# A change to a kernel

A Trainium2 kernel in raw Bass. Each change is traced through the code before it is run; then its result is given, and at the end why.

## The inputs

From the reference program:

~~~python
kernel_name = 'mk_adj_resnorm_d2_adj_r2_90cfc2'
~~~

The reference program's inputs, by name, type and shape:

~~~text
x: float32 [4096, 128]
adj: float32 [4096, 4096]
L0_gnn_x2: float32 [4096, 128]
L0_gnn_eps1: float32 [1]
L0_gnn_eps2: float32 [1]
L0_gnn_W1: float32 [3, 128, 128]
L0_gnn_b1: float32 [3, 128]
L0_gnn_W2: float32 [3, 128, 128]
L0_gnn_b2: float32 [3, 128]
L0_gnn_Wm: float32 [128, 256]
L0_gnn_bm: float32 [128]
L1_gnn_gcn_w: float32 [128, 128]
L1_gnn_gcn_b: float32 [128]
L1_gnn_ln_g: float32 [128]
L1_gnn_ln_b: float32 [128]
L1_gnn_w_in: float32 [128, 512]
L1_gnn_conv_w: float32 [256, 4]
L1_gnn_conv_b: float32 [256]
L1_gnn_w_xp: float32 [256, 40]
L1_gnn_w_dt: float32 [8, 256]
L1_gnn_b_dt: float32 [256]
L1_gnn_A_log: float32 [256, 16]
L1_gnn_D_skip: float32 [256]
L1_gnn_w_out: float32 [256, 128]
~~~

## The kernel

This version passes the check below. Parts that the changes do not touch are left out, as marked.

~~~python
from contextlib import ExitStack
import concourse.bass as bass
from concourse import mybir
F32 = mybir.dt.float32
F32R = mybir.dt.float32r
ALU = mybir.AluOpType
ACT = mybir.ActivationFunctionType
P = 128
N = 4096
D = 128
TILE = 512
TILES = N // TILE
KB = N // P
CH = 4
CHUNKS = KB // CH
CHC = CH * TILE
Q = 4
GROUPS = TILE // 32
RG = TILE // P
LAYERS = 3
DI = 256
H = 2
S = 16
R = 8
TAPS = 4
EPS = 1e-5
def wait(eng, sem, value):
    if not isinstance(value, int) or value > 0:
        eng.wait_ge(sem, value)
AT = dict(pool_rs=5, pool_tail_rs=13, dve_dt=14, act_hn=5, act_hT=6, act_silu=11, act_bc=13,
# ... lines 31 to 33 left out
FILL = (1, 1, 6, 1, 0, 0, 0, 9, 8)
CONV = (0, 0, 0, 0, 0, 0, 0, 4, 4, 0, 0, 0, 0, 0, 0, 0)
PLAN = (2, 4, 1, 2, 3, 3, 3, 0, 0, 0, 0, 2, 3, 3, 3, 3)
AHEAD = sum(PLAN[AT['pe_gcn']:])
C_IN_O = (0, 2, 4, 6)
POOL = (1, 2, 3, 4, 5, 6, 7, 9, 11, 13, 15)
IN_BANK = (1, 2, 3, 4, 5, 6)
CARRIED = tuple(k for k in range(S) if k not in IN_BANK)
B_LOADS = ((1, 2), (3, 4), (5, 6), (7, 9), (11, 13), (15,))
B_LOAD_AT = {3: 2, 5: 3, 8: 4, 11: 5}
POOL_AFTER = {n: 2 if n <= 7 else 3 for n in POOL}
SUM_AFTER = 3
LATE = (S - 2, S - 1)
def gnn_mamba(nc, x, adj, x2, eps1, eps2, W1, b1, W2, b2, Wm, bm, gcn_w, gcn_b, ln_g, ln_b, w_in, conv_w,
              conv_b, w_xp, w_dt, b_dt, A_log, D_skip, w_out, out):
    POOL_B = POOL
    ctx = ExitStack()
    with ctx:
        def sem(name):
            return ctx.enter_context(nc.semaphore(name))
        def sb(name, shape, dt=F32, stack=ctx):
            return stack.enter_context(nc.sbuf_tensor(name, shape, dt))
        adjT = nc.dram_tensor("adjT", ((TILES - 1) * CHUNKS * P, CHC), F32, kind="Internal").ap()
        b_dram = nc.dram_tensor("b_dram", (2 * S, TILE), F32, kind="Internal").ap()
        mid = nc.dram_tensor("mid", (N, D), F32, kind="Internal").ap()
# ... lines 59 to 98 left out
        A = ExitStack()
# ... lines 100 to 103 left out
        NROWS = 4
# ... lines 105 to 115 left out
        B = ExitStack()
        NADJ = 4
# ... lines 118 to 132 left out
        NDA, NPR, NHS = 4, 4, 4
        LAG = 4
# ... lines 135 to 146 left out
        yT = ctx.enter_context(nc.psum_tensor("yT", [P, 2 * TILE], F32))
        turned0 = at + adjc + at
        bank = [yT[:, 0:TILE], yT[:, TILE:]]
        bank += [ctx.enter_context(nc.psum_tensor(f"bank{i}", [P, TILE], F32)) for i in range(2, 8)]
# ... lines 151 to 153 left out
        accB, M0, M1 = bank[7], bank[2], bank[3]
        O = bank[4][:, :].rearrange("p (g d) -> p g d", g=RG)
# ... lines 156 to 159 left out
        XP = 4
# ... lines 161 to 190 left out
        conv_summed, z_product = sem("conv_summed"), sem("z_product")
        u_ready, gate_ready = sem("u_ready"), sem("gate_ready")
        bcdt_product, bcdt_high, bcdt_low = sem("bcdt_product"), sem("bcdt_high"), sem("bcdt_low")
        dt_product = sem("dt_product")
        sp_abs_relu = sem("sp_abs_relu")
        sp_exp, sp_one_plus, sp_log = sem("sp_exp"), sem("sp_one_plus"), sem("sp_log")
        sp_error, sp_corrected, dt_ready = sem("sp_error"), sem("sp_corrected"), sem("dt_ready")
        dtu_ready = sem("dtu_ready")
        B_spread, C_spread = sem("B_spread"), sem("C_spread")
# ... lines 200 to 202 left out
        half_scanned = sem("half_scanned")
        dA_ready, start_set = sem("dA_ready"), sem("start_set")
        dBu_by_dve, dBu_by_pool = sem("dBu_by_dve"), sem("dBu_by_pool")
        scanned, state_kept = sem("scanned"), sem("state_kept")
        C_multiplied, summed = sem("C_multiplied"), sem("summed")
        skip_ready, y_turned, y_ready = sem("skip_ready"), sem("y_turned"), sem("y_ready")
        y_gated, projected = sem("y_gated"), sem("projected")
        last_summed = sem("last_summed")
        last_gated, last_projected = sem("last_gated"), sem("last_projected")
        o_mean, o_squares, o_var_eps, o_inv_dev = sem("o_mean"), sem("o_squares"), sem("o_var_eps"), sem("o_inv_dev")
        o_stats, o_mean_var = sem("o_stats"), sem("o_mean_var")
        o_mean_scaled, o_normed = sem("o_mean_scaled"), sem("o_normed")
        out_stored = sem("out_stored")
        last_stored = [sem(f"last_stored{k}") for k in range(2)]
        zeroed, selectors_ready, w_dt_parts = sem("zeroed"), sem("selectors_ready"), sem("w_dt_parts")
        WLOADS = 32
        XB = KB // XP
        def nB(n):
            return sum(1 for k in POOL_B if k < n)
        NPB = len(POOL_B)
        NVB = S - NPB
        turns = {5: [("B", 0), ("C", 1), ("C", 3), ("C", 5), ("C", 7), ("C", 8), ("B", 12), ("C", 11), ("C", 12), ("C", 14)],
                 6: [("B", 8), ("B", 10), ("C", 9), ("C", 10), ("B", 14), ("C", 13), ("C", 15)]}
        bank_of = {it: k for k in turns for it in turns[k]}
        dA_bank = {1: M1, 2: bank[6], 3: M1, 4: bank[6], 5: bank[6], 6: bank[6]}
        def spread_bank(kind, n):
            return bank[4] if kind == "C" and n in C_IN_O else bank[bank_of[kind, n]]
        def dve_slot(n, par):
            return (n - nB(n) + NVB * par) % 2
        def pool_slot(n, par):
            return (nB(n) + NPB * par) % 2
        def dBu(n, par):
            return dBuP[pool_slot(n, par)] if n in POOL_B else dBuV[dve_slot(n, par)]
        LAST = TILES - 1
        last_dA = ((M0, M1), (bank[7], bank[6]))
        in_bank5 = [k for k in range(S - 1) if k not in C_IN_O]
        def last_spread(n):
            return bank[4] if n in C_IN_O else M0 if n == S - 1 else bank[5]
        def last_B(n):
            i = n - 1 if n < 5 else n - 5
            return (b_sb[i // 2] if n < 5 else adjc[i // CH])[:, i % (2 if n < 5 else CH):i % (2 if n < 5 else CH) + 1, :]
        def last_dBu(n):
            return (dBuV[1], dBuP[1], dBuV[0], dBuP[0])[n % 4]
        def wait_low(eng, it, c):
            if c < 0:
                it, c = it - 1, c + CHUNKS
            if isinstance(it, int) and it <= 0:
                wait(eng, chunk_low, c + 1 if it == 0 else 0)
            elif c == 0:
                eng.wait_ge(low_by_pool, it)
            else:
                eng.wait_ge(chunk_low, (CHUNKS - 1) * it + c + 1)
        def stage_a_over(eng):
            eng.wait_ge(engines_through, 3)
            eng.wait_ge(ax1_summed, 1)
        block = ctx.enter_context(nc.Block())
        def load_rows(eng, quads, it, c):
            for q in quads:
                src = adj[bass.ds(it * TILE, TILE), TILE * c + P * q:TILE * c + P * q + P].rearrange("(g i) c -> i g c", g=GROUPS)
                eng.dma_start(rows[c % NROWS][32 * q:32 * q + 32, :, :], src).then_inc(rows_in[c % NROWS], 16)
        def load_x(eng, src, k, part):
            tiles = slice(XB // CH * part, XB // CH * (part + 1))
            eng.dma_start(xs[k][:, XB * part:XB * (part + 1), :].rearrange("p (t m) d -> p t (m d)", m=CH),
                          src.rearrange("(t p m) d -> p t (m d)", p=P, m=CH)[:, tiles]).then_inc(x_in[2 * part + k], 16)
        @block.sync
        def _(sp):
# ... lines 269 to 274 left out
            def stage_a(it, store):
                for c in range(CHUNKS):
                    sp.wait_ge(chunk_turned, CHUNKS * it + c + 1)
                    if store:
                        sp.dma_start(adjT[bass.ds(((it - 1) * CHUNKS + c) * P, P), :],
                                     at[c % 2][:, :, :].rearrange("p m t -> p (m t)")).then_inc(chunk_stored[c % 2], 16)
                    after = it + (c + NROWS) // CHUNKS
                    load_rows(sp, (0, 1), 0 if isinstance(after, int) and after == TILES else after, (c + NROWS) % CHUNKS)
                    if not store and c in (0, 2):
                        load_x(sp, x, 0, 2 + c // 2)
# ... lines 285 to 296 left out
            def load_adj(a, chunks):
                for c in chunks:
                    if isinstance(a, int) and a == 1 and c < NADJ:
                        sp.wait_ge(chunk_multiplied, CHUNKS * TILES + c + 3)
                    wait(sp, adjT_multiplied, CHUNKS * (a - 1) + c - NADJ + 1)
                    sp.dma_start(adjc[c % NADJ][:, :, :].rearrange("p m t -> p (m t)"),
                                 adjT[bass.ds(((a - 1) * CHUNKS + c) * P, P), :]).then_inc(adjT_in[c % NADJ], 16)
            def load_res(b, par):
                wait(sp, projected, b - 1)
                sp.dma_start(res[par][:, :, :], mid[bass.ds(b * TILE, TILE), :].rearrange("(g p) d -> p g d", g=RG))\
                    .then_inc(x1_tile_in[par], 16)
            def store(b):
                sp.wait_ge(o_normed, RG * (b + 1))
                sp.dma_start(out[bass.ds(b * TILE, TILE), :].rearrange("(g p) d -> p g d", g=RG), o_n[:, :, :])\
                    .then_inc(out_stored, 16)
            def window(b, par, tail, adj_):
                load_res(b, par)
                if adj_:
                    load_adj(b + 2, range(CHUNKS))
                if tail:
                    store(b - 1)
# ... lines 318 to 333 left out
        def _(pool):
# ... lines 335 to 338 left out
            def load(dst, src):
                loads.append(dst)
                pool.dma_start(dst, src).then_inc(weights_in, 16)
# ... lines 342 to 370 left out
            def x_lo(part):
                blocks = slice(XB * part, XB * (part + 1))
                for k in range(2):
                    pool.wait_ge(x_high, 2 * part + k + 1)
                    pool.wait_ge(chunk_low, 2 * part - 1 + k)
                    nc.gpsimd.tensor_tensor(xl[k][:, blocks, :], xs[k][:, blocks, :], xh[k][:, blocks, :], ALU.subtract)\
                        .then_inc(x_low_by_pool, 1)
# ... lines 378 to 393 left out
            def load_res(it, par):
                pool.dma_start(res[par][:, :, :], x[bass.ds(it * TILE, TILE), :].rearrange("(g p) d -> p g d", g=RG))\
                    .then_inc(x_tile_in, 16)
            def norm(it):
                pool.wait_ge(a_var_eps, it + 1)
                nc.gpsimd.tensor_tensor(rs[:, :], ve[:, :], neg_half[:, :], ALU.pow).then_inc(a_inv_dev, 1)
                pool.wait_ge(a_inv_dev, it + 1)
                nc.gpsimd.tensor_tensor(nb[:, :], mr[:, :], rs[:, :], ALU.mult).then_inc(a_mean_scaled, 1)
                pool.wait_ge(x1_normed, RG * (it + 1))
                pool.dma_start(mid[bass.ds(it * TILE, TILE), :].rearrange("(g p) d -> p g d", g=RG), xn[:, :, :])\
                    .then_inc(x1_stored, 16)
                pool.wait_ge(x1_stored, 16 * it + 16)
                pool.dma_start(xm[:, bass.ds(it * CH, CH), :].rearrange("p m d -> p (m d)"),
                               mid[bass.ds(it * TILE, TILE), :].rearrange("(p m) d -> p (m d)", m=CH)).then_inc(x1_in, 16)
            def low_first(it):
                n = CHUNKS * it
                pool.wait_ge(chunk_high, n + 1)
                pool.wait_ge(chunk_multiplied, n - 1)
                nc.gpsimd.tensor_tensor(al[0][:, :], at[0][:, :, :].rearrange("p m t -> p (m t)"), ah[0][:, :], ALU.subtract)\
                    .then_inc(low_by_pool, 1)
# ... lines 414 to 430 left out
            def front_rs(a):
                pool.wait_ge(f_var_eps, a + 1)
                nc.gpsimd.tensor_tensor(rs[:, :], ve[:, :], neg_half[:, :], ALU.pow).then_inc(f_inv_dev, 1)
                pool.wait_ge(f_inv_dev, a + 1)
                nc.gpsimd.tensor_tensor(nb[:, :], mr[:, :], rs[:, :], ALU.mult).then_inc(f_mean_scaled, 1)
            def tail_rs(b):
                pool.wait_ge(o_var_eps, b + 1)
                nc.gpsimd.tensor_tensor(rs2[:, :], ve2[:, :], neg_half[:, :], ALU.pow).then_inc(o_inv_dev, 1)
                pool.wait_ge(o_inv_dev, b + 1)
                nc.gpsimd.tensor_tensor(nb2[:, :], mr2[:, :], rs2[:, :], ALU.mult).then_inc(o_mean_scaled, 1)
            def window(b, par, tail, front):
                for n in range(S):
                    if n in POOL_B:
# ... lines 444 to 454 left out
            def window_last():
                for n in range(1, S):
                    if n < 5:
                        pool.wait_ge(b_in[(n - 1) // 2], 16 * (len(B_LOADS) // 2 * LAST + 1))
                    else:
                        pool.wait_ge(last_b_in[(n - 5) // CH], 16)
                    pool.wait_ge(dtu_ready, LAST + 1)
                    pool.wait_ge(scanned, S * LAST + n - 3)
                    nc.gpsimd.tensor_tensor(last_dBu(n)[:, :, 1:], dtu[1][:, :, :], last_B(n).to_broadcast([P, H, TILE]),
                                            ALU.mult).then_inc(dBu_by_pool, 1)
                    if n == AT['pool_tail_rs']:
                        tail_rs(LAST - 1)
# ... lines 467 to 479 left out
        def _(act):
# ... lines 481 to 484 left out
            def x_hi(part):
                blocks = slice(XB * part, XB * (part + 1))
                for k in range(2):
                    act.wait_ge(x_in[2 * part + k], 16)
                    nc.scalar.activation(xh[k][:, blocks, :], xs[k][:, blocks, :], ACT.Copy).then_inc(x_high, 1)
            def hi(it, c):
                n = CHUNKS * it + c
                act.wait_ge(chunk_turned, n + 1)
                wait(act, chunk_multiplied, n - 1)
                nc.scalar.activation(ah[c % 2][:, :], at[c % 2][:, :, :].rearrange("p m t -> p (m t)"), ACT.Copy)\
                    .then_inc(chunk_high, 1)
            def first(it):
                for k in range(2):
                    act.wait_ge(ax_summed[k], it + 1)
                    nc.scalar.activation(hid[k][0][:, :], acc[k][:, :], ACT.Identity, scale=eps_sb[:, k:k + 1])\
                        .then_inc(layer_in[k], 1)
            def layer(it, l):
                for k in range(2):
                    act.wait_ge(layer_product, 2 * (LAYERS * it + l) + k + 1)
                    nc.scalar.activation(hid[k][l + 1][:, :], lay[k][:, :], ACT.Relu, bias=bias_sb[:, k, l:l + 1])\
                        .then_inc(layer_out, 1)
            def norm_apply(it):
                act.wait_ge(a_mean_scaled, it + 1)
                wait(act, x1_stored, 16 * it)
                for q in range(RG):
                    nc.scalar.activation(xn[:, q, :], ysum[:, q, :], ACT.Identity, bias=nb[:, q:q + 1], scale=rs[:, q:q + 1])\
                        .then_inc(x1_normed, 1)
# ... lines 512 to 561 left out
            def front_ax(a):
                act.wait_ge(ax1_summed, a + 1)
                wait(act, gcn_product, a)
                nc.scalar.activation(axT[:, :], accB[:, :], ACT.Copy).then_inc(ax1_ready, 1)
            def front_relu(a):
                act.wait_ge(gcn_product, a + 1)
                nc.scalar.activation(gT[:, :], M0[:, :], ACT.Relu, bias=gcn_b_sb[:, :]).then_inc(gcn_relu, 1)
            def front_stats(a):
                act.wait_ge(g_turned, a + 1)
# ... lines 571 to 581 left out
            def front_hn(a):
                act.wait_ge(f_mean_scaled, a + 1)
                wait(act, h_turned, a)
                for q in range(RG):
                    nc.scalar.activation(hn[:, q, :], M0g[:, q, :], ACT.Identity, bias=nb[:, q:q + 1],
                                         scale=rs[:, q:q + 1]).then_inc(f_normed, 1)
            def front_hT(a):
                act.wait_ge(h_turned, a + 1)
                wait(act, z_product, H * a)
                nc.scalar.activation(hT[:, 0:TAPS - 1], hT[:, TILE:TILE + TAPS - 1], ACT.Copy).then_inc(history_kept, 1)
                act.wait_ge(history_kept, a + 1)
                nc.scalar.activation(hT[:, TAPS - 1:], M1[:, :], ACT.Identity, bias=ln_b_sb[:, :], scale=ln_g_sb[:, :])\
                    .then_inc(h_ready, 1)
            def front_silu(a, par):
                front_u(a, par)
                front_gate(a, par)
            def front_u(a, par):
                wait(act, y_gated, a - 1)
                for h, m in enumerate((M0, M1)):
                    act.wait_ge(conv_summed, H * a + h + 1)
                    nc.scalar.activation(u[par][:, h, :], m[:, :], ACT.Silu, bias=conv_b_sb[:, h:h + 1]).then_inc(u_ready, 1)
            def front_gate(a, par):
                for h, m in enumerate((M0, M1)):
                    act.wait_ge(z_product, H * a + h + 1)
                    nc.scalar.activation(sz[par][:, 2 * h:2 * h + 2, :].rearrange("p q d -> p (q d)"), m[:, :], ACT.Silu)\
                        .then_inc(gate_ready, 1)
                act.preload_act_table_set("natural_log_exp_and_others")
            def front_bc(a, par, m=M0):
                act.wait_ge(bcdt_product, a + 1)
                wait(act, C_spread, S * (a - 1))
                nc.scalar.activation(bc[par][:, :], m[:, :], ACT.Copy).then_inc(bcdt_high, 1)
                nc.scalar.activation(b_rows[:, :], m[0:S, :], ACT.Copy).then_inc(b_rows_ready, 1)
                act.wait_ge(b_rows_ready, a + 1)
                act.dma_start(b_dram[S * par:S * par + S, :], b_rows[:, :]).then_inc(b_stored, 16)
            def front_sp(a, par, step, ms=(M1, M0)):
                if step == 0:
                    act.wait_ge(dt_product, H * (a + 1))
                    wait(act, dt_ready, a)
                    for h, m in enumerate(ms):
                        nc.scalar.activation(sp_a[:, h, :], m[:, :], ACT.Abs, bias=b_dt_sb[:, h:h + 1]).then_inc(sp_abs_relu, 1)
                        nc.scalar.activation(sp_r[:, h, :], m[:, :], ACT.Relu, bias=b_dt_sb[:, h:h + 1]).then_inc(sp_abs_relu, 1)
                else:
                    act.wait_ge(sp_abs_relu, 4 * a + 4)
                    nc.scalar.activation(sp_a[:, :, :], sp_a[:, :, :], ACT.Exp, scale=-1.0).then_inc(sp_exp, 1)
                    act.wait_ge(sp_exp, a + 1)
# ... lines 627 to 629 left out
            def skip_term(b, par):
                wait(act, summed, S * (b - 1) + 1)
                for h in range(H):
                    nc.scalar.activation(skip[:, h, :], u[par][:, h, :], ACT.Copy, scale=D_sb[:, h:h + 1])\
                        .then_inc(skip_ready, 1)
            def tail_copy(b):
                for h in range(H):
                    act.wait_ge(y_turned, H * b + h + 1)
                    if h == 0:
                        wait(act, projected, b)
                    nc.scalar.activation(y[:, h, :], bank[h], ACT.Copy).then_inc(y_ready, 1)
            def load_B(b, par, load):
                if load == 0:
                    act.wait_ge(b_stored, 16 * (b + 1))
                wait(act, dBu_by_pool, NPB * b + (2 * load - 2 if load > 1 else load - 1))
                states = B_LOADS[load]
                k = states[0]
                rows_ = b_dram[S * par:S * par + S, :]
                if states[-1] - k == 2:
                    rows_ = rows_.rearrange("(k two) t -> two k t", two=2)[1][k // 2:k // 2 + 2, :]
                else:
                    rows_ = rows_[k:k + len(states), :]
                act.dma_start(b_sb[load % 2][:, 0:len(states), :], rows_.partition_broadcast(P)).then_inc(b_in[load % 2], 16)
            def load_B_rest():
                act.wait_ge(adjT_multiplied, CHUNKS * LAST)
                for j in range(3):
                    many = min(CH, S - 5 - CH * j)
                    act.dma_start(adjc[j][:, 0:many, :], b_dram[S + 5 + CH * j:S + 5 + CH * j + many, :].partition_broadcast(P))\
                        .then_inc(last_b_in[j], 16)
            def window_last():
                for n in range(S):
                    k = n - LAG
                    if k < 0:
                        act.wait_ge(scanned, S * LAST + k + 1)
                        nc.scalar.activation(state[:, k % S, :], hs[k % NHS][:, :, TILE], ACT.Copy)\
                            .then_inc(state_kept, 1)
                    if n == 0:
                        act.wait_ge(dt_ready, LAST + 1)
                    elif n == 1:
                        act.wait_ge(C_multiplied, S * LAST)
                    else:
                        act.wait_ge(scanned, S * LAST + n - 1)
                    for h in range(H):
                        nc.scalar.activation(last_dA[n % 2][h][:, :], dt_[1][:, h, :], ACT.Exp, scale=A_sb[:, h, n:n + 1])\
                            .then_inc(dA_ready, 1)
                    if n == AT['act_skip']:
                        skip_term(LAST, 1)
                    if n == 3:
                        tail_copy(LAST - 1)
                    if n == AT['act_ts']:
                        tail_stats(LAST - 1)
                    if n == AT['act_tail']:
                        tail_norm(LAST - 1)
            def window(b, par, tail, front):
                for n in range(S):
                    k = n - LAG
                    if k >= 0 or tail:
                        act.wait_ge(scanned, S * b + k + 1)
                        nc.scalar.activation(state[:, k % S, :], hs[k % NHS][:, :, TILE], ACT.Copy)\
                            .then_inc(state_kept, 1)
                    if n < S:
                        if n == 0:
                            act.wait_ge(dt_ready, b + 1)
                        wait(act, scanned, S * b + n - NDA + 1)
                        if n == 2:
                            wait(act, C_multiplied, S * b)
                        elif n == 3:
                            act.wait_ge(half_scanned, len(IN_BANK) * b + 1)
# ... lines 698 to 703 left out
                    for k in range(first, S if n == S - 1 else min(first + 1, S - 1)):
                        if k not in CARRIED:
                            continue
                        same = [j for j in range(-S, k) if (j % S in POOL_B) == (k in POOL_B)]
# ... lines 708 to 758 left out
            def tail_norm(b):
                act.wait_ge(o_mean_scaled, b + 1)
                wait(act, out_stored, 16 * b)
                for q in range(RG):
                    nc.scalar.activation(o_n[:, q, :], O[:, q, :], ACT.Identity, bias=nb2[:, q:q + 1],
                                         scale=rs2[:, q:q + 1]).then_inc(o_normed, 1)
# ... lines 765 to 796 left out
        def _(dve):
            def x_lo(part):
                blocks = slice(XB * part, XB * (part + 1))
                for k in range(2):
                    dve.wait_ge(x_high, 2 * part + k + 1)
                    nc.vector.tensor_tensor(xl[k][:, blocks, :], xs[k][:, blocks, :], xh[k][:, blocks, :], ALU.subtract)\
                        .then_inc(x_low, 1)
# ... lines 804 to 820 left out
            def lo(it, c):
                n = CHUNKS * it + c
                dve.wait_ge(chunk_high, n + 1)
                wait(dve, chunk_multiplied, n - 1)
                nc.vector.tensor_tensor(al[c % 2][:, :], at[c % 2][:, :, :].rearrange("p m t -> p (m t)"),
                                        ah[c % 2][:, :], ALU.subtract).then_inc(chunk_low, 1)
# ... lines 827 to 867 left out
            def weights_kept():
                for k in range(2):
                    dve.wait_ge(weights_turned, 4 * (k + 1))
                    nc.vector.tensor_copy(w_T[:, 4 * k:4 * k + 4, :].rearrange("p a b -> p (a b)"), bank[5 + k][:, :])\
                        .then_inc(weights_T_ready, 1)
# ... lines 873 to 881 left out
            for h in range(H):
                dve.wait_ge(w_taps_turned, TAPS * (h + 1))
                nc.vector.tensor_copy(w_cv_sb[:, h, :, :].rearrange("p a b -> p (a b)"), bank[5 + h][:, :]).then_inc(w_taps_ready, 1)
            transpose(TILES, 2)
            norm_stats(TILES - 1)
# ... lines 887 to 891 left out
            def front_g(a):
# ... lines 893 to 903 left out
                nc.vector.tensor_scalar(ve[:, :], mv[:, :, 1], EPS, 0.0, ALU.add, ALU.add).then_inc(f_var_eps, 1)
            def front_bclo(a, par, m=M0):
                dve.wait_ge(bcdt_high, a + 1)
                low = slice(4 * S, P)
                nc.vector.tensor_tensor(bc[par][low, :], m[low, :], bc[par][low, :], ALU.subtract).then_inc(bcdt_low, 1)
            def front_spd(a, par):
                dve.wait_ge(sp_one_plus, a + 1)
                nc.vector.scalar_tensor_tensor(sp_a[:, :, :], dtu[par][:, :, :], -1.0, sp_a[:, :, :], ALU.add, ALU.subtract)\
                    .then_inc(sp_error, 1)
            def front_dt(a, par, step):
                if step == 0:
                    dve.wait_ge(sp_error, a + 1)
                    nc.vector.tensor_tensor(sp_r[:, :, :], sp_r[:, :, :], sp_a[:, :, :], ALU.subtract).then_inc(sp_corrected, 1)
                elif step == 1:
                    dve.wait_ge(sp_corrected, a + 1)
                    dve.wait_ge(sp_log, a + 1)
                    nc.vector.tensor_tensor(dt_[par][:, :, :], dt_[par][:, :, :], sp_r[:, :, :], ALU.add).then_inc(dt_ready, 1)
                else:
                    dve.wait_ge(dt_ready, a + 1)
                    nc.vector.tensor_tensor(dtu[par][:, :, :], dt_[par][:, :, :], u[par][:, :, :], ALU.mult).then_inc(dtu_ready, 1)
            def tail_gate(b, par):
                dve.wait_ge(summed, S * (b + 1))
                dve.wait_ge(gate_ready, 2 * b + 2)
                nc.vector.tensor_tensor(yg[:, :, :].rearrange("p q d -> p (q d)"), yT[:, :],
                                        sz[par][:, :, :].rearrange("p q d -> p (q d)"), ALU.mult).then_inc(y_gated, 1)
            def last_gate():
                dve.wait_ge(gate_ready, 2 * TILES)
                for j in range(2):
                    dve.wait_ge(last_summed, j + 1)
                    nc.vector.tensor_tensor(yg[:, 2 * j:2 * j + 2, :].rearrange("p q d -> p (q d)"), yT[:, TILE * j:TILE * j + TILE],
                                            sz[1][:, 2 * j:2 * j + 2, :].rearrange("p q d -> p (q d)"), ALU.mult)\
                        .then_inc(last_gated, 1)
            def tail_stats(b):
# ... lines 937 to 947 left out
                nc.vector.tensor_scalar(ve2[:, :], mv2[:, :, 1], EPS, 0.0, ALU.add, ALU.add).then_inc(o_var_eps, 1)
            def window(b, par, tail, front):
                for n in range(S + 2):
                    if n < S and n not in POOL_B:
                        dve.wait_ge(B_spread, NVB * b + n - nB(n) + 1)
                        if n == 0:
                            dve.wait_ge(dtu_ready, b + 1)
                        wait(dve, scanned, S * b + n - 1)
                        nc.vector.tensor_tensor(dBuV[dve_slot(n, par)][:, :, 1:], dtu[par][:, :, :],
                                                spread_bank("B", n)[:, :].unsqueeze(1).to_broadcast([P, H, TILE]), ALU.mult)\
                            .then_inc(dBu_by_dve, 1)
                    k = n - 1
                    if 0 <= k < S:
# ... lines 961 to 963 left out
                        else:
                            dve.wait_ge(dBu_by_dve, NVB * b + k - nB(k) + 1)
                        wait(dve, state_kept, S * b + k - NHS + 1)
                        wait(dve, C_multiplied, S * b + k - NHS + 1)
                        if k in IN_BANK:
                            last = nc.vector.tensor_tensor_scan(hs[k % NHS][:, 0, 1:], dA_bank[k][:, :], dBu(k, par)[:, 0, 1:],
# ... lines 970 to 979 left out
                    if k >= 0:
# ... lines 981 to 983 left out
                        nc.vector.tensor_tensor(pr[k % NPR][:, :, :], hs[k % NHS][:, :, 1:],
                                                spread_bank("C", k)[:, :].unsqueeze(1).to_broadcast([P, H, TILE]), ALU.mult)\
                            .then_inc(C_multiplied, 1)
                    if tail and n == AT['dve_gate']:
                        tail_gate(b - 1, 1 - par)
# ... lines 989 to 995 left out
            def window_last():
                for n in range(S + 2):
                    if n == 0:
                        dve.wait_ge(B_spread, NVB * LAST + 1)
                        dve.wait_ge(dtu_ready, LAST + 1)
                        nc.vector.tensor_tensor(last_dBu(0)[:, :, 1:], dtu[1][:, :, :],
                                                spread_bank("B", 0)[:, :].unsqueeze(1).to_broadcast([P, H, TILE]), ALU.mult)\
                            .then_inc(dBu_by_dve, 1)
                    k = n - 1
                    if 0 <= k < S:
                        if k == 0:
                            dve.wait_ge(dBu_by_dve, NVB * LAST + 1)
                        else:
                            dve.wait_ge(dBu_by_pool, NPB * LAST + k)
                        dve.wait_ge(state_kept, S * (LAST - 1) + max(k + 1, min(S, S + k - NHS + 1)))
                        dve.wait_ge(C_multiplied, S * LAST + k - NHS + 1)
                        for h in range(H):
                            dve.wait_ge(dA_ready, H * (S * LAST + k) + h + 1)
# ... lines 1014 to 1017 left out
                    if k >= 0:
# ... lines 1019 to 1021 left out
                        nc.vector.tensor_tensor(pr[k % NPR][:, :, :], hs[k % NHS][:, :, 1:],
                                                last_spread(k)[:, :].unsqueeze(1).to_broadcast([P, H, TILE]), ALU.mult)\
                            .then_inc(C_multiplied, 1)
                    if n == AT['dve_gate']:
                        tail_gate(LAST - 1, 0)
# ... lines 1027 to 1045 left out
        def _(pe):
# ... lines 1047 to 1072 left out
            def layer(it, l):
                for k in range(2):
                    if l == 0:
                        pe.wait_ge(layer_in[k], it + 1)
                        pe.wait_ge(weights_T_ready, 2)
                    else:
                        pe.wait_ge(layer_out, 2 * (LAYERS * it + l - 1) + k + 1)
                    mm(lay[k][:, :], w_T[:, LAYERS * k + l, :], hid[k][l][:, :], start=True, stop=True).then_inc(layer_product, 1)
            def merge(it):
                pe.wait_ge(layer_out, 2 * LAYERS * (it + 1))
                for q in range(RG):
                    for k in range(2):
                        last = mm(mrg[:, q, :], hid[k][LAYERS][:, P * q:P * q + P], w_T[:, 2 * LAYERS + k, :],
                                  start=(k == 0), stop=(k == 1))
                last.then_inc(stacks_merged, 1)
            def weights():
                pe.wait_ge(weights_in, 16 * WLOADS)
                pe.wait_ge(consts_set, 4)
                for j in range(2 * LAYERS + 2):
                    nc.tensor.transpose(bank[5 + j // 4][:, D * (j % 4):D * (j % 4) + D], w_nat[:, j, :], ident[:, :])\
                        .then_inc(weights_turned, 1)
                for h in range(H):
                    nc.tensor.transpose(bank[7][:, P * h:P * h + P], w_in_sb[:, P * h:P * h + P], ident[:, :]).then_inc(w_in_turned, 1)
            def stage_a(it, mlp):
                for c in range(CHUNKS):
                    chunk(it, c)
                    if mlp and c in (0, 2, 4):
                        layer(it - 1, c // 2)
                    if mlp and c == 6:
                        merge(it - 1)
                    if not mlp and c == CHUNKS - 2:
                        weights()
# ... lines 1105 to 1109 left out
            for h in range(H):
                for k in range(TAPS):
                    nc.tensor.transpose(bank[5 + h][:, P * k:P * k + P], w_nat[:, TAPS * h + k, :], ident[:, :])\
                        .then_inc(w_taps_turned, 1)
            def adj_tile0(blocks):
                for b in blocks:
                    c, m = b // CH, b % CH
                    if m == 0:
                        pe.wait_ge(chunk_turned, CHUNKS * TILES + c + 1)
                        pe.wait_ge(x1_in, 16 * (c + 1))
                    last = mm(accB[:, :], xm[:, b, :], turned0[c][:, m, :], start=(b == 0), stop=(b == KB - 1))
                    if b == KB - 1:
                        last.then_inc(ax1_summed, 1)
                    elif m == CH - 1:
                        last.then_inc(chunk_multiplied, 1)
            adj_tile0(range(1))
            for l in range(LAYERS):
                layer(TILES - 1, l)
                adj_tile0(range(l + 1, l + 2))
            merge(TILES - 1)
            adj_tile0(range(LAYERS + 1, KB))
            def adj_blocks(a, b0, b1):
                for b in range(b0, b1):
                    c, m = b // CH, b % CH
                    if m == 0:
                        pe.wait_ge(adjT_in[c % NADJ], 16 * (CHUNKS // NADJ * (a - 1) + c // NADJ + 1))
                    if b == 0:
                        wait(pe, ax1_ready, a)
                    last = mm(accB[:, :], xm[:, b, :], adjc[c % NADJ][:, m, :], start=(b == 0), stop=(b == KB - 1))
                    if b == KB - 1:
                        last.then_inc(ax1_summed, 1)
                        pe.wait_ge(ax1_summed, a + 1)
                        pe.sem_inc(adjT_multiplied, 1)
                    elif m == CH - 1:
                        last.then_inc(adjT_multiplied, 1)
            def front_gcn(a):
                pe.wait_ge(ax1_ready, a + 1)
                wait(pe, sp_abs_relu, 4 * a)
                mm(M0[:, :], gcn_w_sb[:, :], axT[:, :], start=True, stop=True).then_inc(gcn_product, 1)
            def front_gtr(a):
                pe.wait_ge(gcn_relu, a + 1)
                for q in range(RG):
                    last = nc.tensor.transpose(M0g[:, q, :], gT[:, P * q:P * q + P], ident[:, :])
                last.then_inc(g_turned, 1)
            def front_tr(a):
                pe.wait_ge(f_normed, RG * (a + 1))
                wait(pe, half_scanned, len(IN_BANK) * (a - 1) + 3)
                for q in range(RG):
                    last = nc.tensor.transpose(M1[:, P * q:P * q + P], hn[:, q, :], ident[:, :])
                last.then_inc(h_turned, 1)
            def front_xc(a, j0, j1):
                for j in range(j0, j1):
                    h, k = j // TAPS, j % TAPS
                    if j == 0:
                        pe.wait_ge(h_ready, a + 1)
                    last = mm((M0, M1)[h][:, :], w_cv_sb[:, h, k, :], hT[:, k:k + TILE], start=(k == 0), stop=(k == TAPS - 1))
                    if k == TAPS - 1:
                        last.then_inc(conv_summed, 1)
            def front_z(a, h):
                m = (M0, M1)[h]
                pe.wait_ge(u_ready, H * a + h + 1)
                for j in range(2):
                    q = 2 * h + j
                    last = mm(m[:, DI * j:DI * j + DI], hT[:, TAPS - 1 + P * q:TAPS - 1 + P * q + P], w_in_sb[:, DI:],
                              start=True, stop=True)
                last.then_inc(z_product, 1)
            def front_dbc(a, par, m=M0):
                if not (isinstance(a, int) and a == 0):
                    pe.wait_ge(gate_ready, 2 * a + 2)
                for h in range(H):
                    pe.wait_ge(u_ready, H * a + h + 1)
                    last = mm(m[:, :], w_xp_sb[:, h, :], u[par][:, h, :], start=(h == 0), stop=(h == 1))
                last.then_inc(bcdt_product, 1)
            def front_dtp(a, par, ms=(M1, M0)):
                pe.wait_ge(bcdt_low, a + 1)
                pe.wait_ge(b_rows_ready, a + 1)
                for h, m in enumerate(ms):
                    mm(m[:, :], w_dth[:, P * h:P * h + P], bc[par][:, :], start=True, stop=False)
                    mm(m[:, :], w_dtl[:, P * h:P * h + P], bc[par][:, :], start=False, stop=True).then_inc(dt_product, 1)
            def bank_free(b, kind, n):
                turn = turns[bank_of[kind, n]]
                i = turn.index((kind, n))
                if (kind, n) == ("B", 8):
                    pe.wait_ge(half_scanned, len(IN_BANK) * (b + 1))
                (k, m), bb = turn[i - 1], b if i >= 1 else b - 1
                if k == "B":
                    wait(pe, dBu_by_dve, NVB * bb + m - nB(m) + 1)
                else:
                    wait(pe, C_multiplied, S * bb + m + 1)
            def spread_B(b, n, par):
                if n == 0:
                    pe.wait_ge(bcdt_low, b + 1)
                bank_free(b, "B", n)
                mm(spread_bank("B", n)[:, :], sel[:, n:n + 1].to_broadcast([P, P]), bc[par][:, :], start=True, stop=True).then_inc(B_spread, 1)
            def spread_C(b, n, par):
                if n not in C_IN_O:
                    bank_free(b, "C", n)
                elif n == C_IN_O[0]:
                    wait(pe, o_normed, RG * (b - 1))
                else:
                    pe.wait_ge(C_multiplied, S * b + C_IN_O[C_IN_O.index(n) - 1] + 1)
                mm(spread_bank("C", n)[:, :], sel[:, S + n:S + n + 1].to_broadcast([P, P]), bc[par][:, :], start=True, stop=True).then_inc(C_spread, 1)
            def last_spread_C(n):
                if n == S - 1:
                    pe.wait_ge(scanned, S * LAST + S - 1)
                elif n == C_IN_O[0]:
                    pe.wait_ge(o_normed, RG * (LAST - 1))
                elif n in C_IN_O:
                    pe.wait_ge(C_multiplied, S * LAST + C_IN_O[C_IN_O.index(n) - 1] + 1)
                elif n == in_bank5[0]:
                    pe.wait_ge(dBu_by_dve, NVB * LAST + 1)
                    pe.wait_ge(C_multiplied, S * LAST)
                else:
                    pe.wait_ge(C_multiplied, S * LAST + in_bank5[in_bank5.index(n) - 1] + 1)
                mm(last_spread(n)[:, :], sel[:, S + n:S + n + 1].to_broadcast([P, P]), bc[1][:, :], start=True, stop=True).then_inc(C_spread, 1)
            def add_turned(src, h, first=False, last=False):
                for q in range(RG):
                    m = mm(yT[:, DI * q + P * h:DI * q + P * h + P], src[:, h, P * q:P * q + P], ident[:, :], is_transpose=True,
                           start=first and h == 0 and q % 2 == 0, stop=last and h == 1 and q % 2 == 1)
                return m
            def sum_skip(b):
                pe.wait_ge(skip_ready, H * (b + 1))
                wait(pe, y_ready, H * b)
                for h in range(H):
                    add_turned(skip, h, first=True)
            def sum_state(b, n):
                pe.wait_ge(C_multiplied, S * b + n + 1)
                for h in range(H):
                    last = add_turned(pr[n % NPR], h, last=n == S - 1)
                last.then_inc(summed, 1)
            def tail_turn(b):
                pe.wait_ge(y_gated, b + 1)
                for h in range(H):
                    for q in range(RG):
                        last = nc.tensor.transpose(bank[h][:, P * q:P * q + P], yg[:, q, P * h:P * h + P], ident[:, :])
                    last.then_inc(y_turned, 1)
            def tail_out(b, par, groups, then):
                if groups[0] == 0:
                    pe.wait_ge(y_ready, H * (b + 1))
                    wait(pe, o_normed, RG * b)
                    if then:
                        pe.wait_ge(C_multiplied, S * (b + 1) + C_IN_O[-1] + 1)
                    pe.wait_ge(x1_tile_in[par], 8 * (b - par) + 16)
                for q in groups:
                    mm(O[:, q, :], ident[:, :], res[par][:, q, :], start=True, stop=False)
                    for h in range(H):
                        last = mm(O[:, q, :], y[:, h, P * q:P * q + P], w_out_sb[:, h, :], start=False, stop=(h == 1))
                if groups[-1] == RG - 1:
                    last.then_inc(projected, 1)
            def adj_step(b, n, front, adj_):
                m = AT['pe_gcn']
                if n < m and front:
                    adj_blocks(b + 1, AHEAD + sum(PLAN[:n]), AHEAD + sum(PLAN[:n + 1]))
                if n >= m and adj_:
                    adj_blocks(b + 2, sum(PLAN[m:n]), sum(PLAN[m:n + 1]))
            def window(b, par, tail, front, adj_):
                for n in range(S + 1):
                    if front and n + 1 < S and n + 1 not in POOL_B:
                        spread_B(b, n + 1, par)
                    if tail and n == 0:
                        for k in LATE:
                            sum_state(b - 1, k)
                    if front and n == AT['pe_gcn']:
                        front_gcn(b + 1)
                    if front and n == AT['pe_gtr']:
                        front_gtr(b + 1)
                    if n == AT['pe_tr']:
                        adj_step(b, n, front, adj_)
                        if front:
                            front_tr(b + 1)
                    if n == SUM_AFTER:
                        sum_skip(b)
                    if n >= SUM_AFTER:
                        sum_state(b, n - SUM_AFTER)
                    if tail and 0 <= n - AT['pe_out'] < 2:
                        half = RG // 2 * (n - AT['pe_out'])
                        tail_out(b - 1, 1 - par, range(half, half + RG // 2), True)
                    if n < S and n != AT['pe_tr']:
                        adj_step(b, n, front, adj_)
                    if front:
                        front_xc(b + 1, sum(CONV[:n]), sum(CONV[:n + 1]))
                        if n == AT['pe_z']:
                            front_z(b + 1, 0)
                            front_z(b + 1, 1)
                        if n == AT['pe_dbc']:
                            front_dbc(b + 1, 1 - par)
                        if n == AT['pe_dt']:
                            front_dtp(b + 1, 1 - par)
                    if tail and n == AT['pe_turn']:
                        tail_turn(b - 1)
                    if n > 0 and front:
                        spread_C(b, n - 1, par)
                    elif n > 0:
                        last_spread_C(n - 1)
                    if front and n == S:
                        spread_B(b + 1, 0, 1 - par)
            pe.wait_ge(w_taps_ready, H)
            pe.wait_ge(w_dt_parts, 2)
            def fill(k):
                adj_blocks(1, sum(FILL[:k]), sum(FILL[:k + 1]))
# ... lines 1310 to 1317 left out
            front_xc(0, TAPS, H * TAPS)
            front_dbc(0, 0, bank[6])
            front_z(0, 0)
            front_z(0, 1)
# ... lines 1322 to 1326 left out
            fill(8)
            pe.wait_ge(sp_abs_relu, 4)
            window(0, 0, False, True, True)
            window(1, 1, True, True, True)
# ... lines 1331 to 1335 left out
            for k in LATE:
                pe.wait_ge(C_multiplied, S * (TILES - 1) + k + 1)
                for j in range(2):
                    for h in range(H):
# ... lines 1340 to 1346 left out
            pe.wait_ge(o_normed, RG * (TILES - 1))
            pe.wait_ge(C_multiplied, S * TILES)
            pe.wait_ge(x1_tile_in[1], 8 * (TILES - 2) + 16)
            for q in range(RG):
# ... lines 1351 to 1364 left out
_INS = ['x', 'adj', 'L0_gnn_x2', 'L0_gnn_eps1', 'L0_gnn_eps2', 'L0_gnn_W1', 'L0_gnn_b1', 'L0_gnn_W2', 'L0_gnn_b2',
# ... lines 1366 to 1368 left out
def kernel(**inputs):
# ... lines 1370 to 1375 left out
    for name in _INS:
        a = np.ascontiguousarray(inputs[name])
        arrays[f"in_{name}"] = a
        args.append(nc.dram_tensor(f"in_{name}", a.shape, _mybir.dt.from_np(a.dtype), kind="ExternalInput").ap())
    out = nc.dram_tensor("out", (4096, 128), _mybir.dt.float32, kind="ExternalOutput").ap()
# ... lines 1381 to 1384 left out
~~~

## The check

Each version is built for the chip and then run in the instruction-level simulator with its race detector on. The run must end, and the outputs must be finite and agree with the reference within bounds. A version can fail by a data race, a semaphore race, a deadlock, NaN or inf, wrong values, a read of memory that it has not written, or a refusal by the build. The simulator fills memory that was never written with NaN and refuses most reads of bytes that still belong to an earlier tile.

## Change 1, to the kernel above

~~~diff
--- before.py
+++ after.py
@@ -221,12 +221,12 @@
             return sum(1 for k in POOL_B if k < n)
         NPB = len(POOL_B)
         NVB = S - NPB
-        turns = {5: [("B", 0), ("C", 1), ("C", 3), ("C", 5), ("C", 7), ("C", 8), ("B", 12), ("C", 11), ("C", 12), ("C", 14)],
+        turns = {5: [("C", 1), ("C", 3), ("C", 5), ("C", 7), ("C", 8), ("B", 12), ("C", 11), ("C", 12), ("C", 14)],
                  6: [("B", 8), ("B", 10), ("C", 9), ("C", 10), ("B", 14), ("C", 13), ("C", 15)]}
         bank_of = {it: k for k in turns for it in turns[k]}
         dA_bank = {1: M1, 2: bank[6], 3: M1, 4: bank[6], 5: bank[6], 6: bank[6]}
         def spread_bank(kind, n):
-            return bank[4] if kind == "C" and n in C_IN_O else bank[bank_of[kind, n]]
+            return M0 if (kind, n) == ("B", 0) else bank[4] if kind == "C" and n in C_IN_O else bank[bank_of[kind, n]]
         def dve_slot(n, par):
             return (n - nB(n) + NVB * par) % 2
         def pool_slot(n, par):
@@ -234,10 +234,10 @@
         def dBu(n, par):
             return dBuP[pool_slot(n, par)] if n in POOL_B else dBuV[dve_slot(n, par)]
         LAST = TILES - 1
-        last_dA = ((M0, M1), (bank[7], bank[6]))
+        last_dA = ((bank[7], bank[6]), (M0, M1))
         in_bank5 = [k for k in range(S - 1) if k not in C_IN_O]
         def last_spread(n):
-            return bank[4] if n in C_IN_O else M0 if n == S - 1 else bank[5]
+            return bank[4] if n in C_IN_O else bank[7] if n == S - 1 else bank[5]
         def last_B(n):
             i = n - 1 if n < 5 else n - 5
             return (b_sb[i // 2] if n < 5 else adjc[i // CH])[:, i % (2 if n < 5 else CH):i % (2 if n < 5 else CH) + 1, :]
@@ -666,10 +666,12 @@
                     if n == 0:
                         act.wait_ge(dt_ready, LAST + 1)
                     elif n == 1:
-                        act.wait_ge(C_multiplied, S * LAST)
+                        act.wait_ge(dBu_by_dve, NVB * LAST + 1)
                     else:
                         act.wait_ge(scanned, S * LAST + n - 1)
                     for h in range(H):
+                        if n == 0 and h == 1:
+                            act.wait_ge(C_multiplied, S * LAST)
                         nc.scalar.activation(last_dA[n % 2][h][:, :], dt_[1][:, h, :], ACT.Exp, scale=A_sb[:, h, n:n + 1])\
                             .then_inc(dA_ready, 1)
                     if n == AT['act_skip']:
@@ -1145,6 +1147,8 @@
             def front_gcn(a):
                 pe.wait_ge(ax1_ready, a + 1)
                 wait(pe, sp_abs_relu, 4 * a)
+                if not isinstance(a, int) or a:
+                    pe.wait_ge(dBu_by_dve, NVB * (a - 1) + 1)
                 mm(M0[:, :], gcn_w_sb[:, :], axT[:, :], start=True, stop=True).then_inc(gcn_product, 1)
             def front_gtr(a):
                 pe.wait_ge(gcn_relu, a + 1)
@@ -1199,7 +1203,12 @@
             def spread_B(b, n, par):
                 if n == 0:
                     pe.wait_ge(bcdt_low, b + 1)
-                bank_free(b, "B", n)
+                    if isinstance(b, int) and b == 0:
+                        pe.wait_ge(gate_ready, 2)
+                    else:
+                        pe.wait_ge(sp_abs_relu, 4 * b + 4)
+                else:
+                    bank_free(b, "B", n)
                 mm(spread_bank("B", n)[:, :], sel[:, n:n + 1].to_broadcast([P, P]), bc[par][:, :], start=True, stop=True).then_inc(B_spread, 1)
             def spread_C(b, n, par):
                 if n not in C_IN_O:
@@ -1266,6 +1275,8 @@
                 for n in range(S + 1):
                     if front and n + 1 < S and n + 1 not in POOL_B:
                         spread_B(b, n + 1, par)
+                    if n == 0:
+                        adj_step(b, n, front, adj_)
                     if tail and n == 0:
                         for k in LATE:
                             sum_state(b - 1, k)
@@ -1278,13 +1289,14 @@
                         if front:
                             front_tr(b + 1)
                     if n == SUM_AFTER:
+                        adj_step(b, n, front, adj_)
                         sum_skip(b)
                     if n >= SUM_AFTER:
                         sum_state(b, n - SUM_AFTER)
                     if tail and 0 <= n - AT['pe_out'] < 2:
                         half = RG // 2 * (n - AT['pe_out'])
                         tail_out(b - 1, 1 - par, range(half, half + RG // 2), True)
-                    if n < S and n != AT['pe_tr']:
+                    if n < S and n not in (0, SUM_AFTER, AT['pe_tr']):
                         adj_step(b, n, front, adj_)
                     if front:
                         front_xc(b + 1, sum(CONV[:n]), sum(CONV[:n + 1]))
~~~

### Trace

1. Hunks in diff order.
- `turns`, `spread_bank`: ("B", 0) leaves bank[5] and goes to M0 (bank[2]). The ring of bank[5] now starts at ("C", 1).
- `last_dA`, `last_spread`: the two bank pairs swap parity, and C 15 of the last window goes to bank[7].
- ACT `window_last`: step 1 waits `dBu_by_dve` instead of `C_multiplied`. The old wait moves to n=0, h=1.
- `front_gcn`: adds a `dBu_by_dve` wait for a > 0.
- `spread_B`: n=0 waits `gate_ready` or `sp_abs_relu`, with no `bank_free`.
- PE `window`: `adj_step` runs earlier in steps 0 and 3 and is excluded from its old place there.

2. B 0 written into M0 in steady state. In window b, M0 takes `front_gcn(b+1)`, the g transposes, conv h=0, z h=0, dbc, and from `front_dtp(..., ms=(M1, M0))` the h=1 product. Does `spread_B(b+1, 0)` at n == S overwrite anything unread? The last reader of M0 is `front_sp` step 0, four ACT activations that each increment `sp_abs_relu`, gated by `dt_product`. For b'=1 the wait is 8, which is both fronts in full; for b'=7 it is 32. The `bc` copy, `b_rows` and the DVE `front_bclo` precede dtp through `bcdt_low` and `b_rows_ready`. M0 is free when the wait passes.

3. Can that wait hang PE? `front_sp(b')` needs `dt_product`, issued by PE earlier in the same window, and `dt_ready` of the previous front. Before this point PE has issued `sum_state(b, 13)` and C 15. ACT's printed window waits ask for `scanned` up to S*b+12, and DVE reaches that without any later PE product: pr slots are recycled every four states and state 13 is already queued on PE. `front_sp`'s place in ACT's window is not printed, but `dt_ready` of b' is needed at n=0 of the next window. No cycle appears.

4. B 0 overwritten in M0. The reader is DVE at n=0: `dtu * spread_bank("B", 0)`, incrementing `dBu_by_dve`. DVE gives NVB=5 increments a window (S=16, 11 in POOL). In window b, `front_gcn(b+1)` waits 5*b+1: 1 for a=1, 6 for a=2, 31 for a=7. The sixth increment is the first of window 1, which is the n=0 multiply. The symbolic case passes `not isinstance(a, int)` and gets the wait as well. The multiply needs `B_spread`, `dtu_ready` and an old `scanned`, all available before gcn, so the new wait ends. Only one engine raises `dBu_by_dve`, so no value is ambiguous.

5. Window 0. `spread_B(0, 0)` waits `gate_ready` 2. Its call lies in left-out lines, but it waits `bcdt_low` 1, which needs `front_dbc(0, 0, bank[6])`. That is printed directly before `front_z(0, 0)` and `front_z(0, 1)`, and those are followed by the left-out lines 1322–1326, so the call falls after the z products unless it sits nowhere that could have passed. ACT reads M0 in `front_gate` h=0, so 2 covers it. Could ACT put the gate behind `front_sp(0)`, with PE's dtp(0) still to come? `front_gate` ends in `preload_act_table_set("natural_log_exp_and_others")`, the set for sp's Exp and log, so the gate belongs before sp. Where dtp(0) writes is not printed. The `ms` parameter and the dbc override to bank[6] show that the first front can use other banks, but they do not prove it. This stays a small open risk.

6. bank[5] without B 0. `bank_free(b, "C", 1)` has i=0, so it takes turn[-1] = ("C", 14) with bb=b-1 and waits S*(b-1)+15: -1 for b=0 (skipped), 15 for b=1. C 14 of the window before has then been read. C 3 waits on C 1 as before. ("B", 0) is no longer in `bank_of`, but `spread_bank` tests it first, and the `else` in `spread_B` keeps it out of `bank_free`. For b=0, startup users of bank[5] are earlier, and PE waits `sp_abs_relu` 4 before window 0.

7. Last window, dA at n=0. h=0 writes bank[7], which is accB. Its last reader is ACT's own `front_ax(7)`, after `ax1_summed` 8, and no later adjacency block should remain. ACT is strict FIFO by the Trainium skill's TensorE page, and the read was completed long before through the chain that ends in `dt_ready` 8. h=1 writes bank[6], last used by C 15 of window 6; the inserted wait `C_multiplied` 112 = 16*7 precedes it. That DVE multiply needs states 0 to 11 kept and `summed` of state 11, neither of which depends on ACT's n=0. It closes without a hang.

8. Last window, dA at n=1. M0 holds B 0 of window 7, so the wait is `dBu_by_dve` 5*7+1 = 36, raised by DVE's printed n=0 multiply. M1 was last read by ACT's own `front_sp(7)`, and its in-bank dA scans in window 6 came before `front_tr`. For n=2 the wait `scanned` 113 means scan 0 is done, so bank[7]/bank[6] are free; n=15 waits 126, meaning scan 13 is done, for M0/M1. The scan's operand lines are left out; by the printed names they index `last_dA`.

9. C 15 into bank[7]. `pe.wait_ge(scanned, S * LAST + S - 1)` = 127 means scans 0 to 14 are done. n=14 is even and uses (bank[7], bank[6]), so that pair has been consumed, while n=15 lives in M0/M1. The swap of `last_dA` and the swap of `last_spread` match. Leaving C 15 in M0 would have collided with dA 15; it was moved. Transposes after `last_summed` come after both the scan and the multiply of state 15.

10. `adj_step` moves. Could a step run twice, if `pe_tr` were 0 or 3? FILL sums to 26 and PLAN to 32, and AHEAD should equal FILL's 26, so `pe_gcn` is 2 (2+4 before it). `pe_tr` is unprinted, but `front_tr` waits `f_normed`, made by ACT at `act_hn=5` and followed by `act_hT=6`, so a value near 5 or 6 is indicated and not 3. At n=0, blocks 26 and 27 run (chunk 6, m=2,3): no `m == 0`, hence no wait. At n=1, blocks 28–31 follow. At n=2 block 0 of b+2 runs, and at n=3 blocks 1 and 2, again with no wait. Block order in accB is kept, start and stop flags are the same, and `sum_skip` writes yT's own banks. A delay of two matmuls before `sum_state` blocks nothing.

11. PSUM collisions. M0 during B 0 is touched only by PE and then by DVE, ordered by `B_spread`. ACT's in-bank dA of states 1 and 3 is in M1, and those of 2, 4, 5 and 6 are in bank[6]; both are separate banks from M0. The broadcast operand on DVE stays one PSUM input plus one SBUF input, which is legal.

12. Weighing. Every printed reuse of M0, bank[5], bank[6] and bank[7] has a matching wait. The riskiest new access is gcn writing M0 over B 0, closed by `pe.wait_ge(dBu_by_dve, NVB * (a - 1) + 1)`. Left over are the unprinted startup order and `pe_tr`. The forecast is a pass.

Verdict before the run: it passes the check (chance of passing: 84 in 100).

### Result

The version passed the check. It also gave the right result on a Trainium2 chip.

## Why change 1 passed

A near version failed with a data race:

~~~text
PsumBankConflict: PSUM bank conflict (core 0): Activation WRITE(bank2) and the earlier PE WRITE(bank2) both use PSUM bank 2, partitions 0-31, and nothing orders them: the earlier instruction is PE instruction #3342 and engine Activation is only synchronized with PE instructions through #3323.
Prior Instruction I-7245 :  PE Matmult wait:S[sp_abs_relu]>=32 out=[dt.float32@bank2_set:[[512, 128], [1, 512]]] in=[dt.float32r@bc1_set:[[512, 128], [1, 512]], dt.float32r@sel_set:[[32, 128], [0, 128]]] start_tensor_calc=True stop_tensor_calc=True tile_size=(128, 128) tile_position=(0, 0)  update:S[B_spread]++1
[cut]
~~~

From that version to this one:

~~~diff
--- before.py
+++ after.py
@@ -235,8 +235,8 @@
             return dBuP[pool_slot(n, par)] if n in POOL_B else dBuV[dve_slot(n, par)]
         LAST = TILES - 1
-        last_dA = ((M0, M1), (bank[7], bank[6]))
+        last_dA = ((bank[7], bank[6]), (M0, M1))
         in_bank5 = [k for k in range(S - 1) if k not in C_IN_O]
         def last_spread(n):
-            return bank[4] if n in C_IN_O else M0 if n == S - 1 else bank[5]
+            return bank[4] if n in C_IN_O else bank[7] if n == S - 1 else bank[5]
         def last_B(n):
             i = n - 1 if n < 5 else n - 5
@@ -667,8 +667,10 @@
                         act.wait_ge(dt_ready, LAST + 1)
                     elif n == 1:
-                        act.wait_ge(C_multiplied, S * LAST)
+                        act.wait_ge(dBu_by_dve, NVB * LAST + 1)
                     else:
                         act.wait_ge(scanned, S * LAST + n - 1)
                     for h in range(H):
+                        if n == 0 and h == 1:
+                            act.wait_ge(C_multiplied, S * LAST)
                         nc.scalar.activation(last_dA[n % 2][h][:, :], dt_[1][:, h, :], ACT.Exp, scale=A_sb[:, h, n:n + 1])\
                             .then_inc(dA_ready, 1)
~~~

The change moves B 0 from bank[5] to M0, which is bank 2. The near version broke in the last window. With `last_dA = ((M0, M1), ...)`, ACT's first Exp of `window_last` writes M0 after `scanned` 109, which concerns window 6 only, and `dt_ready` 8. `dt_ready` follows `front_sp`, and `spread_B(7, 0)` also starts from `front_sp`, through `sp_abs_relu` 4*7+4 = 32. The two branches are not ordered with each other.

The near version's message shows this. The earlier instruction is a PE matmul waiting on `sp_abs_relu` >= 32, reading sel and updating `B_spread`, so it is B 0 of window 7. ACT is synchronized only through PE #3323, before #3342. The Activation instruction is cut off; by the printed `window_last` it is the n = 0, h = 0 Exp, since the next write to M0, at n = 2, waits for `scanned` 113, which comes after DVE has read B 0.

Here n = 0 goes to bank[7] and bank[6], the latter after `act.wait_ge(C_multiplied, S * LAST)`. M0 is first written at n = 1, after `act.wait_ge(dBu_by_dve, NVB * LAST + 1)` = 36. DVE's multiply raises that count after reading B 0, so both PE's write and DVE's read are past.

The original kernel had the same M0 write, but its B 0 lay in bank[5].

The rule is in the message and in the Trainium skill's PSUM page: two engines on one bank and quadrant must be ordered. The near version on a chip: not run.

The trace in hindsight. The forecast was right. Step 8 decided it: M0 holds B 0 of window 7, and ACT waits for `dBu_by_dve` 5*7+1 = 36. Step 7 covers the other half, the n = 0 banks. Step 12 named `front_gcn` as riskiest; the near version failed in the last window instead. Step 5 rested on left-out startup lines, step 10 guessed `pe_tr`, step 7 assumed no adjacency block remains and an unprinted `summed` wait, and step 9 touched unprinted tail lines. The pass settles these for this build in the simulator, and the chip run gave the right result. No second fault was named.

To carry over. When a buffer moves into a PSUM bank that another engine reuses in a final or special window, check that the reuse waits for the moved buffer's reader. A semaphore that only shares an ancestor with the new writer does not order the two.
